# A change to a kernel

A Trainium2 kernel in raw Bass. Each change is traced through the code before it is run; then its result is given, and at the end why.

## The inputs

From the reference program:

~~~python
kernel_name = 'mk_adaln_d1_jaxref_r8_8dd2cb'
~~~

The reference program's inputs, by name, type and shape:

~~~text
L0_attn_feature: float32 [32, 256, 128]
L0_attn_wq_w: float32 [128, 128]
L0_attn_wq_b: float32 [128]
L0_attn_w2_w: float32 [128]
L0_attn_w2_b: float32 [1]
L0_attn_ln_g: float32 [128]
L0_attn_ln_b: float32 [128]
L0_ffn_router_w: float32 [128, 8]
L0_ffn_router_b: float32 [8]
L0_ffn_W1: float32 [8, 128, 512]
L0_ffn_b1: float32 [8, 512]
L0_ffn_W2: float32 [8, 512, 128]
L0_ffn_b2: float32 [8, 128]
L0_c: float32 [32, 128]
L0_wmod: float32 [128, 768]
~~~

## The kernel

This version passes the check below. Parts that the changes do not touch are left out, as marked.

~~~python
from contextlib import ExitStack
import concourse.bass as bass
from concourse import mybir
F32 = mybir.dt.float32
I32 = mybir.dt.int32
U32 = mybir.dt.uint32
ALU = mybir.AluOpType
ACT = mybir.ActivationFunctionType
AX = mybir.AxisListType
B, T, D = 32, 256, 128
W = 64
TB = 16
NBLK = T // TB
NSLOT = W // TB
G, GB = 4, B // 4
E, F = 8, 512
FC = F // 128
TOK = B * TB
NTOK = B * T
NROWT = NBLK * G
NSCAN = NBLK - NSLOT
LN_EPS = 1e-5
NFIRST = B // 4
MASKED = -1e37
TAKEN = -3e38
Q32 = 32
BY_QUADRANT = [g * GB + b8 for b8 in range(GB) for g in range(G)]
BY_QUADRANT_KEYS = [(g * GB + b8, k) for b8 in range(GB) for k in range(2) for g in range(G)]
CHUNKS = ((0, 6, 56), (6, 4, 42), (10, 3, 32), (13, 3, 32))
TILE0 = [sum(c[2] for c in CHUNKS[:n]) for n in range(len(CHUNKS))]
NTILES = sum(c[2] for c in CHUNKS)
MAXB = max(c[1] for c in CHUNKS)
MAXR = G * MAXB
MAXT = max(c[2] for c in CHUNKS)
RING = 8
LEAD = 5
for _blk0, _nb, _nt in CHUNKS:
    assert _nt >= 2 * G * _nb + E - 1
SEGMENTS = ((0, 3, None, 0, None), (3, 7, 0, 14, None), (7, 10, 1, 14, 0), (10, 12, 2, 16, 1))
TAIL = ((3, 32, (10, 11, 12)),)
TICKS = 21
STEP0 = 2
NEXT_Q = STEP0 + 8
STREAMS = {}
# ... lines 45 to 61 left out
def ring_uses(k, q):
    return (k - q + RING - 1) // RING
OUT, HIDDEN, RELU, OUTPUT, DONE = 1, 2, 3, 4, 5
def packed(k):
    return min(k // 2, 8)
CHUNK_USES = {}
WORD0, PACK = {}, {}
NWORDS = _streams()
def adaln_block_kernel(nc, feature, wq_w, wq_b, w2_w, w2_b, ln_g, ln_b, router_w, router_b,
                       W1, b1, W2, b2, c, wmod, out):
    h2_dram = nc.dram_tensor("h2_dram", [NTOK, D], F32, kind="Internal").ap()
    y_dram = nc.dram_tensor("y_dram", [1 + 2 * NTOK + 128 * NTILES + RING, D], F32, kind="Internal").ap()
    with ExitStack() as ctx:
        def sb(name, shape, dtype=F32):
            return ctx.enter_context(nc.sbuf_tensor(name, shape, dtype))
        def sem(name):
            return ctx.enter_context(nc.semaphore(name))
        ps_h = ctx.enter_context(nc.psum_tensor("ps_h", [128, 2, 512], F32))
        ps_y = ctx.enter_context(nc.psum_tensor("ps_y", [128, 512], F32))
        ps_x = ctx.enter_context(nc.psum_tensor("ps_x", [128, 512], F32))
        ps_wide = ctx.enter_context(nc.psum_tensor("ps_wide", [128, 1024], F32))
        ps_scan = ctx.enter_context(nc.psum_tensor("ps_scan", [128, 512], F32))
        ps_epi = ctx.enter_context(nc.psum_tensor("ps_epi", [128, 512], F32))
        x_sb = sb("x_sb", [128, NBLK, G, D])
        h_T = sb("h_T", [128, NBLK, TOK])
        w1_sb = sb("w1_sb", [128, E, F + FC])
        w2_sb = sb("w2_sb", [128, E, FC, D])
        ring_rows = sb("ring_rows", [128, 2, GB, D])
        ring_T = sb("ring_T", [128, B, W])
        q_blk = sb("q_blk", [128, B, Q32])
        score = sb("score", [128, GB, W])
        coef = score[:, :, :].rearrange("p b k -> p (b k)").rearrange("p (l c) -> p l c", c=Q32)
        prob = score
        o_rows = sb("o_rows", [128, GB, D])
        s_T = sb("s_T", [128, GB, 2, Q32])
        r_pad = sb("r_pad", [128, TB + 1, Q32])
        cross = sb("cross", [128, TB + 1, Q32])
        prod = sb("prod", [128, TB + 1, TB])
        wgt = sb("wgt", [128, TB, TB])
        coef_bd = sb("coef_bd", [128, GB, G, Q32])
        own_g = sb("own_g", [128, G])
        v_rows = sb("v_rows", [128, GB, D])
        prob_T = sb("prob_T", [128, GB, 2, Q32])
        mask = sb("mask", [128, NSLOT, W])
        below = sb("below", [128, TB])
        diag = sb("diag", [128, TB])
        unit = sb("unit", [128, 2 * TB - 1])
        ident = sb("ident", [128, 128])
        small = sb("small", [128, 16 * TB])
        m_score, m_old, z_part, z_zero, m_rel = (small[:, 8 * k:8 * k + 8] for k in range(5))
        neg_max = small[:, 64:64 + TB]
        z_inv = small[:, 144:145]
        tmp_r = sb("tmp_r", [128, TB, GB])
        tmp_d = sb("tmp_d", [128, TB, GB])
        col = sb("col", [128, TB + 1])
        gate_T = sb("gate_T", [128, 512])
        y_T = sb("y_T", [128, 512])
        z_sb = sb("z_sb", [128, G, D])
        h2_row = sb("h2_row", [128, G, D])
        h2_T = y_T
        stats = sb("stats", [128, G, 6])
        idle = sb("idle", [128, 1])
        mv = sb("mv", [128, G, 2])
        eps_t = sb("eps_t", [128, NROWT])
        mhalf = sb("mhalf", [128, NROWT])
        rstd = sb("rstd", [128, G])
        nmean = sb("nmean", [128, G])
        nmr = sb("nmr", [128, G])
        minus1 = sb("minus1", [128, G])
# ... lines 131 to 150 left out
        tot_flat = prod[:, :, :].rearrange("p a b -> p (a b)")
        inc_flat = wgt[:, :, :].rearrange("p a b -> p (a b)")
        tiles_e = sb("tiles_e", [128, E])
        tiles_to = sb("tiles_to", [128, E])
# ... lines 155 to 184 left out
        w2_col = sb("w2_col", [128, 1])
        w2b_col = sb("w2b_col", [128, 1])
        mod_T = sb("mod_T", [128, 2, B])
        g_scale = sb("g_scale", [128, G, D])
# ... lines 189 to 245 left out
        s_zg = sem("s_zg")
        s_x1 = sem("s_x1")
        s_lg = sem("s_lg")
        s_rt = sem("s_rt")
        s_etop = sem("s_etop")
        s_q_ps = sem("s_q_ps")
        s_q = sem("s_q")
        s_s_ps = sem("s_s_ps")
        s_sm = sem("s_sm")
        s_cen = sem("s_cen")
        s_ez = sem("s_ez")
        s_p = sem("s_p")
        s_pT = sem("s_pT")
        s_o_ps = sem("s_o_ps")
        s_o = sem("s_o")
        s_r_ps = sem("s_r_ps")
        s_r = sem("s_r")
        s_cross = sem("s_cross")
        s_max = sem("s_max")
        s_e = sem("s_e")
        s_prod = sem("s_prod")
        s_sum = sem("s_sum")
        s_zsum = sem("s_zsum")
        s_col = sem("s_col")
        s_row = sem("s_row")
        s_coef_T = sem("s_coef_T")
        s_coef = sem("s_coef")
        s_v_ps = sem("s_v_ps")
        s_v = sem("s_v")
        s_vT_ps = sem("s_vT_ps")
        s_vT = sem("s_vT")
        s_ring = sem("s_ring")
        s_rows = sem("s_rows")
        s_h2a = sem("s_h2a")
        s_h2r = sem("s_h2r")
        s_h2st = sem("s_h2st")
        s_h2ps = sem("s_h2ps")
# ... lines 283 to 304 left out
        def wait_apart(eng, semaphore, value):
            value = value if isinstance(value, int) else eng.snap(value)
            eng.wait_ge(s_const, 1)
            eng.wait_ge(semaphore, value)
        def load_rows(eng, n):
            eng.dma_start(rows_in[n % 4], feature[4 * n:4 * (n + 1)].rearrange("b (h p) d -> p (b h) d", p=128)
                          ).then_inc(s_x2[n % 4], 16)
        def norm_banks(n):
            return (ps_x, ps_y) if n % 2 == 0 else (ps_scan, ps_epi)
        @block.sync
        def _(sp):
# ... lines 316 to 322 left out
            sp.dma_start(w2_col[:, :], w2_w.rearrange("(d a) -> d a", a=1)).then_inc(s_attn_w, 16)
            sp.dma_start(w2b_col[:, :], w2_b.rearrange("(d a) -> d a", a=1).to_broadcast([128, 1])
                         ).then_inc(s_attn_w, 16)
            sp.dma_start(lng_bc, ln_g.rearrange("(a d) -> a d", a=1).to_broadcast([128, D])).then_inc(s_attn_w, 16)
            sp.dma_start(lnb_bc, ln_b.rearrange("(a d) -> a d", a=1).to_broadcast([128, D])).then_inc(s_attn_w, 16)
            sp.dma_start(rw_sb[:, :], router_w).then_inc(s_router, 16)
            sp.dma_start(rb_sb[:, :], router_b.rearrange("(a e) -> a e", a=1).to_broadcast([128, E])
                         ).then_inc(s_router, 16)
            sp.dma_start(b2_sb[:, :, :], b2.rearrange("(a e) d -> a e d", a=1)).then_inc(s_router, 16)
            for b in range(B):
                g, b8 = b // GB, b % GB
                sp.dma_start(x_sb[TB * b8:TB * (b8 + 1), :, g, :],
                             feature[b].rearrange("(k t) d -> t k d", t=TB)).then_inc(s_x, 16)
# ... lines 336 to 341 left out
            def store_values(s):
                slot = s % NSLOT
                sp.wait_ge(s_v, 2 * s + 2)
                for g in range(G):
                    row = Q32 * g + TB * (slot % 2)
                    sp.dma_start(ring_rows[row:row + TB, slot // 2, :, :],
                                 v_rows[Q32 * g:Q32 * g + TB, :, :]).then_inc(s_ring, 16)
            def store_h2(blk):
                sp.wait_ge(s_h2r, blk + 1)
                sp.dma_start(h2_dram[TOK * blk:TOK * (blk + 1), :].rearrange("(g p) d -> p g d", p=128),
                             h2_row[:, :, :]).then_inc(s_h2st, 16)
            def load_results(blk):
# ... lines 354 to 358 left out
                if blk >= 2:
                    sp.wait_ge(s_out[b], 16 * G * (blk // 2))
                else:
                    sp.wait_ge(s_shift, 1)
                for k in range(2):
# ... lines 364 to 367 left out
            def store_result(blk):
                sp.wait_ge(s_res, blk + 1)
                for g in range(G):
                    sp.dma_start(out[GB * g:GB * (g + 1), TB * blk:TB * (blk + 1), :],
                                 yc[:, blk % 2, 0, g, :]).then_inc(s_out[blk % 2], 16)
            def rows_stored(blocks):
                sp.wait_ge(s_ring, 16 * G * blocks + ROWS0)
                sp.sem_inc(s_rows, 1)
# ... lines 376 to 378 left out
            for s0, s1, _, _, comb in SEGMENTS:
                for s in range(s0, s1):
                    first = None if comb is None else CHUNKS[comb][0] + 2 * (s - s0)
                    if first is not None:
                        load_results(first)
# ... lines 384 to 398 left out
            sp.wait_ge(s_ring, 16 * G * NSCAN + ROWS0)
            sp.wait_ge(s_h2st, 16 * NBLK + SEED)
            for b in range(2):
                sp.wait_ge(s_out[b], 16 * G * (NBLK // 2))
            for q in range(RING):
                sp.wait_ge(s_give[q], 16 * CHUNK_USES[len(CHUNKS) - 1][q] + 16)
        @block.gpsimd
        def _(pool):
            n = [0]
            def order(ins):
                ins.then_inc(s_pool, 1)
                n[0] += 1
                pool.wait_ge(s_pool, n[0])
            order(pool.memset(ident[:, :], 0.0))
            order(pool.affine_select(out=ident[:, :], in_=ident[:, :], compare_op=ALU.not_equal, fill=1.0,
                                     base=0, pattern=[[-1, 128]], channel_multiplier=1))
            pool.sem_inc(s_ident, 1)
            order(pool.memset(mask[:, :, :], 0.0))
            order(pool.memset(below[:, :], 1.0))
            order(pool.memset(diag[:, :], 0.0))
            order(pool.memset(unit[:, :], 0.0))
            order(pool.memset(q_blk[:, :, :], 0.0))
            order(pool.memset(r_pad[:, 0:TB, :], 0.0))
            order(pool.memset(r_pad[:, TB, :], 1.0))
            order(pool.memset(coef_bd[:, :, :, :], 0.0))
            order(pool.memset(own_g[:, :], 0.0))
            for g in range(G):
                order(pool.memset(own_g[Q32 * g:Q32 * g + TB, g:g + 1], 1.0))
            order(pool.memset(eps_t[:, :], LN_EPS))
            order(pool.memset(mhalf[:, :], -0.5))
            order(pool.memset(minus1[:, :], -1.0))
            for e in range(E):
                order(pool.memset(rank_w[:, e:e + 1], float(E - e)))
            for i in range(8):
                order(pool.memset(pow8[:, i:i + 1], float(8 ** i)))
            pool.wait_ge(s_pool, n[0])
            order(pool.memset(unit[:, TB - 1:TB], 1.0))
            for g in range(G):
                rows = slice(Q32 * g, Q32 * (g + 1))
                order(pool.affine_select(out=below[rows, :], in_=below[rows, :], compare_op=ALU.is_gt, fill=0.0,
                                         base=0, pattern=[[-1, TB]], channel_multiplier=1))
                order(pool.affine_select(out=diag[rows, :], in_=diag[rows, :], compare_op=ALU.not_equal, fill=1.0,
                                         base=0, pattern=[[-1, TB]], channel_multiplier=1))
# ... lines 442 to 458 left out
            pool.wait_ge(s_pool, n[0])
            pool.memset(small[:, :], 0.0).then_inc(s_const, 1)
            for k in range(NFIRST):
                tiles = slice(8 * k, 8 * (k + 1))
# ... lines 463 to 468 left out
                if k == 2:
                    pool.wait_ge(s_x, 16 * B)
                    pool.wait_ge(s_pro, PRO_GATES)
                for blk in range(3 * (k - 2), min(3 * (k - 1), NBLK)) if k >= 2 else ():
                    m = pool.tensor_tensor(x_sb[:, blk, :, :], x_sb[:, blk, :, :], g_shift, ALU.add)
            m.then_inc(s_shift, 1)
# ... lines 475 to 477 left out
            def rstd_of(n_th):
                pool.wait_ge(s_mvv, n_th * G)
                pool.tensor_tensor(rstd[:, :], mv[:, :, 1], eps_t[:, 0:G], ALU.add).then_inc(s_var, 1)
                pool.tensor_tensor(nmean[:, :], mv[:, :, 0], minus1[:, :], ALU.mult).then_inc(s_var, 1)
                pool.wait_ge(s_var, 3 * n_th - 1)
                pool.tensor_tensor(rstd[:, :], rstd[:, :], mhalf[:, 0:G], ALU.pow).then_inc(s_var, 1)
                pool.wait_ge(s_var, 3 * n_th)
                pool.tensor_tensor(nmr[:, :], nmean[:, :], rstd[:, :], ALU.mult).then_inc(s_rs, 1)
            taken_by = [None] * RING
            def gather(key, n):
                chunk, k, _, tile0, _ = STREAMS[key]
                blk0, nb, _ = CHUNKS[chunk]
                q = n % k % RING
                if taken_by[q] is not None:
                    pool.wait_ge(s_xTp, taken_by[q] + 1)
                taken_by[q] = tile0 + n
                pool.indirect_dma_start(xg[:, q, :], None, h2_dram[0:TOK * (blk0 + nb), :],
                                        bass.IndirectOffsetOnAxis(take_row[:, tile0 + n:tile0 + n + 1], 0)
                                        ).then_inc(s_xg[q], 16)
            def scatter(key, n):
                _, k, _, tile0, _ = STREAMS[key]
                q = n % k % RING
                pool.wait_ge(s_yo, tile0 + n + 1 + SEED2)
                pool.indirect_dma_start(y_dram, bass.IndirectOffsetOnAxis(give_row[:, tile0 + n:tile0 + n + 1], 0),
                                        y_out[:, q, :], None).then_inc(s_give[q], 16)
            def begin(key):
                pool.wait_ge(s_tabs, STREAMS[key][0] + 1)
                blk0, nb, _ = CHUNKS[STREAMS[key][0]]
                pool.wait_ge(s_h2st, 16 * (blk0 + nb) + SEED)
                for n in range(LEAD):
                    gather(key, n)
            def body(blk, key, it):
                k, times = STREAMS[key][1:3] if key else (0, 0)
                for t in range(TICKS if blk is not None else k + DONE + 1):
                    if blk is not None and t == 1:
                        rstd_of(2 * blk + 1)
                    if blk is not None and t == EPI_NORM - 1:
                        rstd_of(2 * blk + 2)
                    if t < k and it * k + t + LEAD < k * times:
                        gather(key, it * k + t + LEAD)
                    if 0 <= t - DONE < k:
                        scatter(key, it * k + t - DONE)
            for blk in range(NSLOT - 1):
                body(blk, None, 0)
            for n, (s0, s1, chunk, _, _) in enumerate(SEGMENTS):
                key = ("seg", n) if chunk is not None else None
                if key:
                    begin(key)
# ... lines 526 to 532 left out
        def _(act):
            load_rows(act, 1)
            load_rows(act, 3)
            act.wait_ge(s_cond, 48)
            act.activation(c_exp, c_sb, ACT.Exp, scale=-1.0).then_inc(s_cexp, 1)
            act.wait_ge(s_moded, 1)
            for n in range(NFIRST):
                act.wait_ge(s_xt1, n + 1)
                for i in range(8):
                    b, half = 4 * n + i // 2, i % 2
                    m = act.activation(h_T[:, 8 * half:8 * (half + 1), TB * b:TB * (b + 1)],
                                       norm_banks(n)[i // 4][:, 128 * (i % 4):128 * (i % 4 + 1)].rearrange(
                                           "p (k t) -> p k t", t=TB),
                                       ACT.Identity, scale=mod_T[:, 1, b:b + 1], bias=mod_T[:, 0, b:b + 1])
                m.then_inc(s_h, 1)
            act.wait_ge(s_const, 1)
# ... lines 549 to 551 left out
            def tanh_values(blk, slot, done):
                wait_apart(act, s_yT, blk + SEED)
                wait_apart(act, s_vT, done)
                act.activation(gate_T[:, :].rearrange("p (b t) -> p b t", t=TB),
                               ring_T[:, :, bass.ds(slot * TB, TB)], ACT.Tanh).then_inc(s_tanh, 1)
            def scale_attn(blk, groups):
                if 0 in groups:
                    act.wait_ge(s_rs, 2 * blk + 1)
                for g in groups:
                    act.activation(z_sb[:, g, :], ps_epi[:, D * g:D * (g + 1)], ACT.Identity,
                                   scale=rstd[:, g:g + 1], bias=nmr[:, g:g + 1]).then_inc(s_z, 1)
            def normalise(blk, g):
                if g == 0:
                    wait_apart(act, s_rs, 2 * blk + 2)
                act.activation(z_sb[:, g, :], x_sb[:, blk, g, :], ACT.Identity,
                               scale=rstd[:, g:g + 1], bias=nmr[:, g:g + 1]).then_inc(s_xn, 1)
            def h2_cols(blk):
                act.wait_ge(s_h2ps, blk + 1)
                act.activation(h2_T[:, :], ps_epi[:, :], ACT.Copy).then_inc(s_h2, 1)
            def top_exp(blk):
                act.wait_ge(s_rt, blk * N_RT + RT_DTOP)
                act.activation(etop, dtop, ACT.Exp).then_inc(s_etop, 1)
            def queries_out(s):
                act.wait_ge(s_q_ps, s + 1)
                act.activation(q_blk[:, :, 0:TB], ps_scan[:, :].rearrange("p (b t) -> p b t", t=TB), ACT.Identity,
                               scale=w2_col[:, 0:1], bias=wqb_w2[:, 0:1]).then_inc(s_q, 1)
            def window_exp(s):
                act.wait_ge(s_cen, s + 1)
                act.activation(prob[:, :, :], score[:, :, :], ACT.Exp).then_inc(s_p, 1)
            def zero_exp(s):
                act.activation(z_zero, m_old, ACT.Exp, scale=-1.0, bias=w2b_col[:, 0:1]).then_inc(s_ez, 1)
            def old_rows(s):
                act.wait_ge(s_o_ps, s + 1 + SEED)
                act.activation(o_rows[:, :, :], ps_wide[:, :].rearrange("p (b d) -> p b d", d=D),
                               ACT.Copy).then_inc(s_o, 1)
            def values_out(s, half):
                act.wait_ge(s_v_ps, 2 * s + 1 + half)
                if half == 0:
                    act.wait_ge(s_ring, 16 * G * s + ROWS0)
                act.activation(v_rows[:, 4 * half:4 * half + 4, :],
                               ps_wide[:, 512 * half:512 * (half + 1)].rearrange("p (b d) -> p b d", d=D),
                               ACT.Copy).then_inc(s_v, 1)
            def step_exp(s, j):
                act.wait_ge(s_max, s * TB + j + 1)
                act.activation(wgt[:, j, 0:j + 1], cross[:, 0:j + 1, j], ACT.Exp,
                               bias=neg_max[:, j:j + 1]).then_inc(s_e, 1)
            def tile_cols(n, i):
                act.wait_ge(s_xTp, n + i + 1)
                act.wait_ge(s_h1, n + i + 1)
                act.activation(x_T[:, i % 2, :], ps_x[:, 0:128], ACT.Copy).then_inc(s_xT, 1)
            def relu(n, i, f):
                if f == 0:
                    act.wait_ge(s_h1, n + i + 1 + SEED2)
                    act.wait_ge(s_y, n + i + 1)
                m = act.activation(hid[:, i % 2, f, :], ps_h[:, i % 2, 128 * f:128 * (f + 1)], ACT.Relu,
                                   bias=w1_cur[:, i % 3, F + f:F + f + 1])
                if f == FC - 1:
                    m.then_inc(s_hid, 1)
            def tile_out(n, i, used):
                act.wait_ge(s_y, n + i + 1 + SEED2)
                act.wait_ge(s_give[i % RING], 16 * used + 16)
                act.activation(y_out[:, i % RING, :], ps_y[:, 0:128], ACT.Copy).then_inc(s_yo, 1)
            def body(s, blk, done, scan, key, it, n):
                k = STREAMS[key][1] if key else 0
                for t in range(TICKS if blk is not None else k + DONE + 1):
                    if scan:
                        if STEP0 <= t < STEP0 + TB:
# ... lines 619 to 654 left out
            for n, (s0, s1, chunk, k, _) in enumerate(SEGMENTS):
                key = ("seg", n) if chunk is not None else None
                with act.Fori(s0, s1) as s:
                    tile = s * k + (STREAMS[key][3] - s0 * k) if key else 0
                    body(s, s + NSLOT - 1, 2 * s + 2 + SEED2, True, key, s - s0, tile)
            body(None, NBLK - 1, None, False, None, 0, 0)
            for n in range(len(TAIL)):
# ... lines 662 to 664 left out
        def _(pe):
# ... lines 666 to 671 left out
            for n, k in enumerate((0, 1)):
                m = pe.matmul(ps_scan[:, B * n:B * (n + 1)], wmod_sb[:, D * k:D * (k + 1)], c_T,
                              start=True, stop=True)
            m.then_inc(s_mod, 1)
            pe.wait_ge(s_ctrep, 1)
            for dst, k in ((ps_wide[:, 0:512], 2), (ps_wide[:, 512:1024], 5), (ps_h[:, 0, :], 4), (ps_h[:, 1, :], 3)):
                for g in range(G):
                    m = pe.matmul(dst[:, D * g:D * (g + 1)], c_rep[:, g, :],
                                  wmod_sb[:, D * k:D * (k + 1)], start=True, stop=True)
            m.then_inc(s_gprod, 1)
            def transpose_groups(dst, src, sem_done):
                for g in range(G):
                    m = pe.transpose(dst[:, 128 * g:128 * (g + 1)], src[:, 128 * g:128 * (g + 1)], ident[:, :])
                m.then_inc(sem_done, 1)
# ... lines 686 to 695 left out
            for half in range(2):
                if half:
                    pe.wait_ge(s_ring, 1)
                else:
                    pe.wait_ge(s_vT, SEED2)
                    pe.wait_ge(s_pro, PRO_GATES)
                for b in range(B):
                    g, b8 = b // GB, b % GB
                    m = pe.matmul(ps_wide[Q32 * g:Q32 * (g + 1), 128 * b8:128 * (b8 + 1)],
                                  ring_T[:, b, Q32 * half:Q32 * (half + 1)], ident[:, :], start=True, stop=True)
                m.then_inc(s_rows_ps, 1)
            def y_to_rows(blk):
                pe.wait_ge(s_yT, blk + 1 + SEED)
                transpose_groups(ps_epi, y_T, s_ytok)
            def h2_to_cols(blk):
                pe.wait_ge(s_h2r, blk + 1)
                for g in range(G):
                    m = pe.transpose(ps_epi[:, 128 * g:128 * (g + 1)], h2_row[:, g, :], ident[:, :])
                m.then_inc(s_h2ps, 1)
            def logits(blk):
                pe.wait_ge(s_h2, blk + 1)
                for g in range(G):
                    m = pe.matmul(ps_epi[:, E * g:E * (g + 1)], h2_T[:, 128 * g:128 * (g + 1)], rw_sb[:, :],
                                  start=True, stop=True)
                m.then_inc(s_lg, 1)
            def queries(s):
                pe.wait_ge(s_r, s * N_R + SEED)
                pe.matmul(ps_scan[:, :], wq_sb[:, :], h_T[:, (s + NSLOT) % NBLK, :], start=True,
                          stop=True).then_inc(s_q_ps, 1)
            def scores(s):
                pe.wait_ge(s_q, s + 1)
                wait_apart(pe, s_vT, 2 * s + SEED2)
                for b in BY_QUADRANT:
                    g, b8 = b // GB, b % GB
                    m = pe.matmul(ps_scan[Q32 * g:Q32 * (g + 1), W * b8:W * (b8 + 1)], q_blk[:, b, :],
                                  ring_T[:, b, :], start=True, stop=True)
                m.then_inc(s_s_ps, 1)
            def cross_scores(s):
                wait_apart(pe, s_pT, s + 1)
                for b, k in BY_QUADRANT_KEYS:
                        g, b8 = b // GB, b % GB
                        quad = slice(Q32 * g, Q32 * (g + 1))
                        m = pe.matmul(ps_scan[quad, TB * b8:TB * (b8 + 1)], s_T[quad, b8, k, :],
                                      prob_T[quad, b8, k, 0:TB], start=(k == 0), stop=(k == 1))
                m.then_inc(s_r_ps, 1)
            def weigh_old(s):
                wait_apart(pe, s_rows, s + 1)
                for b, k in BY_QUADRANT_KEYS:
                        g, b8 = b // GB, b % GB
                        quad = slice(Q32 * g, Q32 * (g + 1))
                        m = pe.matmul(ps_wide[quad, D * b8:D * (b8 + 1)], prob_T[quad, b8, k, :],
                                      ring_rows[quad, k, b8, :], start=(k == 0), stop=(k == 1))
                m.then_inc(s_o_ps, 1)
            def values_cols(s):
                for half in range(2):
                    wait_apart(pe, s_coef, 2 * s + 1 + half)
                    if half == 0:
                        pe.wait_ge(s_o, s + 1)
                    for b8 in range(4 * half, 4 * half + 4):
                        at = 512 * half + G * TB * (b8 % 4)
                        m = pe.matmul(ps_wide[:, at:at + G * TB], o_rows[:, b8, :],
                                      coef_bd[:, b8, :, 0:TB], start=True, stop=True)
                    m.then_inc(s_vT_ps, 1)
            def values_rows(s, half):
                for b8 in range(4 * half, 4 * half + 4):
                    m = pe.matmul(ps_wide[:, D * b8:D * (b8 + 1)], coef_bd[:, b8, :, :], o_rows[:, b8, :],
                                  start=True, stop=True)
                m.then_inc(s_v_ps, 1)
            def route(n):
# ... lines 765 to 768 left out
                pe.matmul(ps_epi[:, 256:256 + E * nr], ones[:, :], pick[:, 0:nr, :], start=True,
                          stop=True).then_inc(s_rank, 1)
                for m in range(2 * t0, 2 * (t0 + nr)):
                    q, c, r = m // 4, m // 2 % 2, m % 2
# ... lines 773 to 776 left out
            def tile_transpose(n, i, used):
                pe.wait_ge(s_xg[i % RING], 16 * used + 16)
                pe.wait_ge(s_xT, n + i + 1)
                pe.transpose(ps_x[:, 0:128], xg[:, i % RING, :], ident[:, :]).then_inc(s_xTp, 1)
            def tile_hidden(n, i):
                pe.wait_ge(s_xT, n + i + 1 + SEED)
                pe.wait_ge(s_w1c, n + i + 1)
                pe.wait_ge(s_hid, n + i + 1)
                for f in range(FC):
                    m = pe.matmul(ps_h[:, i % 2, 128 * f:128 * (f + 1)], w1_cur[:, i % 3, 128 * f:128 * (f + 1)],
                                  x_T[:, i % 2, :], start=True, stop=True)
                m.then_inc(s_h1, 1)
            def tile_output(n, i, e):
                pe.wait_ge(s_hid, n + i + 1 + SEED2)
                pe.wait_ge(s_yo, n + i + SEED2)
                for f in range(FC):
                    pe.matmul(ps_y[:, 0:128], hid[:, i % 2, f, :], w2_sb[:, e, f, :], start=(f == 0), stop=False)
                pe.matmul(ps_y[:, 0:128], ones[0:1, :], b2_sb[0:1, e, :], start=False, stop=True).then_inc(s_y, 1)
            pe.wait_ge(s_attn_w, 16 * 6)
            pe.wait_ge(s_router, 16 * 3)
# ... lines 797 to 849 left out
        def _(dve):
            n = [0]
            def order(ins):
                ins.then_inc(s_pro, 1)
                n[0] += 1
                dve.wait_ge(s_pro, n[0])
# ... lines 856 to 881 left out
            def first_stats(k):
                dve.wait_ge(s_x2[k % 4], 16 * (k // 4 + 1))
                for i in range(8):
                    m = dve.bn_stats(st_all[:, 8 * k + i, :], rows_in[k % 4][:, i, :])
                m.then_inc(s_st1, 1)
                dve.wait_ge(s_st1, k + 1)
                for i in range(8):
                    m = dve.bn_aggr(mv_all[:, 8 * k + i, :], st_all[:, 8 * k + i, :])
                m.then_inc(s_mv1, 1)
            def first_scale(k):
                dve.wait_ge(s_rstd1, 2 * k + 2)
                for i in range(8):
                    n_th = 8 * k + i
                    m = dve.tensor_scalar(rows_in[k % 4][:, i, :], rows_in[k % 4][:, i, :], mv_all[:, n_th, 0:1],
                                          rstd_all[:, n_th:n_th + 1], ALU.subtract, ALU.mult)
                m.then_inc(s_xn1, 1)
            first_stats(0)
            first_stats(1)
            def clip(dst, src):
                order(dve.tensor_copy(ga_sb, src))
                order(dve.scalar_tensor_tensor(ga_abs, ga_sb, -1.0, ga_sb, ALU.mult, ALU.max))
                order(dve.tensor_scalar(ga_abs, ga_abs, 0.25, None, ALU.max))
                order(dve.tensor_scalar(ga_sgn, ga_sb, 0.0, 2.0, ALU.is_ge, ALU.mult))
                order(dve.scalar_tensor_tensor(dst, ga_sgn, -1.0, ga_abs, ALU.add, ALU.mult))
# ... lines 906 to 933 left out
            def gate_h(blk):
                dve.wait_ge(s_tanh, blk + 1)
                dve.scalar_tensor_tensor(y_T[:, :], gate_T[:, :], 1.0, h_T[:, blk, :], ALU.add,
                                         ALU.mult).then_inc(s_yT, 1)
            def norm_stats(src, n_th):
                for g in range(G):
                    m = dve.bn_stats(stats[:, g, :], src(g))
                m.then_inc(s_st, 1)
                dve.wait_ge(s_st, n_th)
                dve.tensor_copy(idle[:, :], stats[:, G - 1, 0:1])
                for g in range(G):
                    dve.bn_aggr(mv[:, g, :], stats[:, g, :]).then_inc(s_mvv, 1)
            def stats_attn(blk):
                dve.wait_ge(s_ytok, blk + 1)
                norm_stats(lambda g: ps_epi[:, D * g:D * (g + 1)], blk + 1)
# ... lines 949 to 978 left out
            def over_e(v):
                return v.unsqueeze(2).to_broadcast([128, G, E])
            def over_g(v):
                return v.unsqueeze(1).to_broadcast([128, G, E])
            def route_a(blk):
                k = [0]
                def step(ins):
                    ins.then_inc(s_rt, 1)
                    k[0] += 1
                    dve.wait_ge(s_rt, blk * N_RT + k[0])
# ... lines 989 to 1006 left out
                def step(ins, last=False):
                    ins.then_inc(s_rt, 1)
                    k[0] += 1
                    if not last:
                        dve.wait_ge(s_rt, blk * N_RT + k[0])
# ... lines 1012 to 1018 left out
            def route(n):
# ... lines 1020 to 1024 left out
                def step(ins):
                    ins.then_inc(s_route, 1)
                    n_route[0] += 1
                    dve.wait_ge(s_route, n_route[0])
# ... lines 1029 to 1037 left out
                count = pick[:, 0:nr, :].rearrange("p r e -> p (r e)").rearrange("p (e k) -> p e k", e=E)
                step(dve.tensor_tensor(count, inc[:, :, nr - 1:nr].to_broadcast([128, E, nr]),
                                       tile_lim[:, 0:nr].unsqueeze(1).to_broadcast([128, E, nr]), ALU.is_gt))
                step(dve.tensor_reduce(tiles_e[:, :], count, AX.X, ALU.add))
                step(dve.tensor_tensor_scan(tiles_to[:, :], ones[:, 0:E], tiles_e[:, :], 0.0, ALU.mult, ALU.add))
                step(dve.tensor_tensor(base_e[:, :], tiles_to[:, :], tiles_e[:, :], ALU.subtract))
                step(dve.tensor_tensor(inc, inc, tot, ALU.subtract))
                step(dve.scalar_tensor_tensor(inc, base_e[:, :].unsqueeze(2).to_broadcast([128, E, nr]),
                                              128.0, inc, ALU.mult, ALU.add))
                step(dve.tensor_tensor(pick[:, 0:nr, :], rank, inc.rearrange("p e r -> p r e"), ALU.add))
                for k, hot in enumerate((hot1, hot2)):
                    step(dve.tensor_tensor(scratch[k], pick[:, 0:nr, :], hot[:, rows, :], ALU.mult))
                    step(dve.tensor_reduce(slot_f[:, k, 0:nr], scratch[k], AX.X, ALU.add))
                step(dve.tensor_copy(slot_i[:, :, 0:nr], slot_f[:, :, 0:nr]))
                step(dve.tensor_scalar(part_i[:, 0, :, 0:nr], slot_i[:, :, 0:nr], 127, None, ALU.bitwise_and))
# ... lines 1053 to 1056 left out
                for q in range(t0 // 2, (t0 + nr) // 2):
                    two, h = slice(2 * q, 2 * q + 2), q % 2
                    if q >= 2:
                        dve.wait_ge(s_tab, 4 * (q - 1))
                    dve.tensor_tensor(oh_lo[h], iota_q[:, :].unsqueeze(1).unsqueeze(1).to_broadcast([128, 2, 2, 128]),
                                      lo_f[:, :, two].unsqueeze(3).to_broadcast([128, 2, 2, 128]), ALU.is_equal)
                    dve.tensor_tensor(oh_hi[h][:, :, :, 0:nt],
                                      iota_q[:, 0:nt].unsqueeze(1).unsqueeze(1).to_broadcast([128, 2, 2, nt]),
                                      hi_f[:, :, two].unsqueeze(3).to_broadcast([128, 2, 2, nt]),
                                      ALU.is_equal).then_inc(s_hi, 1)
                    dve.wait_ge(s_hi, q + 1)
                    dve.tensor_tensor(oh_hi[h][:, :, :, 0:nt], oh_hi[h][:, :, :, 0:nt],
                                      token1[:, :, two].unsqueeze(3).to_broadcast([128, 2, 2, nt]),
                                      ALU.mult).then_inc(s_oh, 1)
                ends = z_flat[:, 0:nt * (E - 1)].rearrange("p (j e) -> p j e", e=E - 1)
                step(dve.tensor_tensor(ends, iota_q[:, 0:nt].unsqueeze(2).to_broadcast([128, nt, E - 1]),
                                       tiles_to[:, 0:E - 1].unsqueeze(1).to_broadcast([128, nt, E - 1]), ALU.is_ge))
                step(dve.tensor_reduce(exp_f[:, 0:nt], ends, AX.X, ALU.add))
                word0, m, words = PACK[n]
                in_words = exp_f[:, 0:nt].rearrange("p (w i) -> p w i", i=m)
                step(dve.tensor_tensor(in_words, in_words, pow8[:, 0:m].unsqueeze(1).to_broadcast([128, words, m]),
                                       ALU.mult))
                step(dve.tensor_reduce(word_f[:, 0:words], in_words, AX.X, ALU.add))
                step(dve.tensor_copy(experts[:, word0:word0 + words], word_f[:, 0:words]))
                dve.wait_ge(s_tab, 2 * (t0 + nr))
                number, less, second, empty, away = (tab[:, k, 0:nt] for k in range(5))
                step(dve.tensor_copy(number, ps_epi[:, 0:nt]))
                step(dve.tensor_scalar(less, number, -1.0, 0.0, ALU.add, ALU.max))
                step(dve.tensor_scalar(second, number, float(NTOK), -float(NTOK), ALU.is_gt, ALU.mult))
                step(dve.tensor_tensor(take_row[:, tiles], less, second, ALU.add))
# ... lines 1087 to 1092 left out
            def tile_weights(n, i, e):
                wait_apart(dve, s_hid, n + (i if i >= 3 else SEED2))
                dve.tensor_copy(w1_cur[:, i % 3, :], w1_sb[:, e, :]).then_inc(s_w1c, 1)
            def combine(i, blk, b, half):
# ... lines 1097 to 1107 left out
                elif i < 3 * G:
                    dve.tensor_tensor(y1, y1, g_ffn[:, g, :], ALU.mult).then_inc(s_cmb, 1)
                else:
                    m = dve.tensor_tensor(y1, y1, x_sb[:, blk, g, :], ALU.add)
                    m.then_inc(s_cmb if i < 4 * G - 1 else s_res, 1)
            def window_max(s):
                dve.wait_ge(s_s_ps, s + 1)
                dve.scalar_tensor_tensor(score[:, :, :], ps_scan[:, :].rearrange("p (b k) -> p b k", k=W),
                                         w2b_col[:, 0:1],
                                         mask[:, s % NSLOT, :].unsqueeze(1).to_broadcast([128, GB, W]),
                                         ALU.add, ALU.add).then_inc(s_sm, 1)
                dve.wait_ge(s_sm, s * N_SM + 1)
                dve.tensor_reduce(m_score, score[:, :, :], AX.X, ALU.max).then_inc(s_sm, 1)
                dve.wait_ge(s_sm, s * N_SM + 2)
                dve.tensor_scalar(m_old, m_score, w2b_col[:, 0:1], None, ALU.max).then_inc(s_sm, 1)
                dve.wait_ge(s_sm, s * N_SM + 3)
                dve.tensor_tensor(score[:, :, :], score[:, :, :], m_old.unsqueeze(2).to_broadcast([128, GB, W]),
                                  ALU.subtract).then_inc(s_cen, 1)
                dve.transpose(s_T[:, :, :, :].rearrange("p b k i -> p (b k) i"),
                              ps_scan[:, :].rearrange("p (n c) -> p n c", c=Q32))
            def window_sum(s):
                dve.wait_ge(s_p, s + SEED + 1)
                dve.wait_ge(s_o_ps, s + SEED)
                dve.transpose(prob_T[:, :, :, :].rearrange("p b k i -> p (b k) i"),
                              prob[:, :, :].rearrange("p b (k c) -> p (b k) c", c=Q32)).then_inc(s_pT, 1)
                dve.tensor_scalar(m_rel, m_old, w2b_col[:, 0:1], None, ALU.subtract).then_inc(s_sm, 1)
                dve.wait_ge(s_sm, s * N_SM + 4)
                dve.tensor_tensor(tmp_d[:, :, :], diag[:, :].unsqueeze(2).to_broadcast([128, TB, GB]),
                                  m_rel.unsqueeze(1).to_broadcast([128, TB, GB]), ALU.mult).then_inc(s_sm, 1)
                dve.tensor_reduce(z_part, prob[:, :, :], AX.X, ALU.add).then_inc(s_sm, 1)
                dve.wait_ge(s_sm, s * N_SM + 6)
                dve.wait_ge(s_ez, s + 1)
                dve.tensor_tensor(r_pad[:, TB, 0:GB], z_part, z_zero, ALU.add).then_inc(s_sm, 1)
            def build_system(s):
                dve.wait_ge(s_r_ps, s + 1)
                r_v = ps_scan[:, 0:GB * TB].rearrange("p (b j) -> p j b", j=TB)
                dve.tensor_tensor(tmp_r[:, :, :], r_v, below[:, :].unsqueeze(2).to_broadcast([128, TB, GB]),
                                  ALU.mult).then_inc(s_r, 1)
                dve.wait_ge(s_r, s * N_R + SEED + 1)
                dve.wait_ge(s_sm, (s + 1) * N_SM)
                dve.tensor_tensor(r_pad[:, 0:TB, 0:GB], tmp_r[:, :, :], tmp_d[:, :, :], ALU.add).then_inc(s_r, 1)
                dve.wait_ge(s_r, s * N_R + SEED + 2)
                dve.transpose(cross[:, :, :], r_pad[:, :, :]).then_inc(s_r, 1)
                dve.wait_ge(s_r, s * N_R + SEED + 3)
                dve.tensor_copy(cross[:, 0:TB, TB], cross[:, TB, 0:TB]).then_inc(s_cross, 1)
            def step_max(s, j):
                if j == 0:
                    dve.wait_ge(s_cross, s + 1)
                else:
                    dve.wait_ge(s_col, s * TB + j)
                dve.tensor_reduce(neg_max[:, j:j + 1], cross[:, 0:j + 1, j], AX.X, ALU.max,
                                  negate=True).then_inc(s_max, 1)
            def step_mix(s, j, place):
                dve.wait_ge(s_e, s * TB + j + 1)
                if j:
                    dve.wait_ge(s_row, s * TB + j)
                dve.scalar_tensor_tensor(prod[:, TB, 0:j + 1], wgt[:, j, 0:j + 1], 1.0, cross[:, 0:j + 1, TB],
                                         ALU.mult, ALU.mult, accum_out=col[:, TB:TB + 1]).then_inc(s_zsum, 1)
                dve.tensor_tensor(prod[:, 0:TB, 0:j + 1], cross[:, 0:j + 1, 0:TB].rearrange("p l i -> p i l"),
                                  wgt[:, j, 0:j + 1].unsqueeze(1).to_broadcast([128, TB, j + 1]),
                                  ALU.mult).then_inc(s_prod, 1)
                dve.wait_ge(s_zsum, s * TB + j + 1)
                dve.reciprocal(z_inv, col[:, TB:TB + 1]).then_inc(s_sum, 1)
                place(4 * j + 1)
                dve.wait_ge(s_prod, s * TB + j + 1)
                dve.tensor_reduce(col[:, 0:TB], prod[:, 0:TB, 0:j + 1], AX.X, ALU.add).then_inc(s_sum, 1)
                place(4 * j + 2)
                dve.wait_ge(s_sum, 2 * (s * TB + j + 1))
                dve.tensor_scalar(cross[:, j, 0:TB + 1], col[:, :], z_inv, None, ALU.mult).then_inc(s_col, 1)
                place(4 * j + 3)
            def step_row(s, j):
                dve.scalar_tensor_tensor(cross[:, 0:j + 1, j], wgt[:, j, 0:j + 1], z_inv,
                                         unit[:, TB - 1 - j:TB], ALU.mult, ALU.mult).then_inc(s_row, 1)
            def coefficients(s):
                dve.wait_ge(s_row, s * TB + TB)
                dve.transpose(coef[:, :, :], cross[:, 0:TB, :]).then_inc(s_coef_T, 1)
                dve.wait_ge(s_coef_T, s + 1)
                for half in range(2):
                    some = slice(4 * half, 4 * half + 4)
                    dve.tensor_tensor(coef_bd[:, some, :, 0:TB].rearrange("p b g l -> p g b l"),
                                      coef[:, :, some].rearrange("p l b -> p b l").unsqueeze(1).to_broadcast(
                                          [128, G, 4, TB]),
                                      own_g[:, :].unsqueeze(2).unsqueeze(3).to_broadcast([128, G, 4, TB]),
                                      ALU.mult).then_inc(s_coef, 1)
            def values_cols(s, half):
                wait_apart(dve, s_vT_ps, 2 * s + 1 + half)
                some = slice(4 * half, 4 * half + 4)
                dve.tensor_copy(ring_T[:, :, bass.ds((s % NSLOT) * TB, TB)].rearrange(
                                    "p (g b) t -> p g b t", g=G)[:, :, some, :],
                                ps_wide[:, 512 * half:512 * half + 4 * G * TB].rearrange(
                                    "p (b g t) -> p g b t", g=G, t=TB)
                                ).then_inc(s_vT, 1)
# ... lines 1200 to 1203 left out
            def body(s, blk, scan, key, it, n, comb, more=True):
                k = STREAMS[key][1] if key else 0
                m = packed(k)
                words = [dve.value_load(experts[0:1, bass.ds(it * (k // m) + WORD0[key] + w, 1)], min_val=0,
                                        max_val=8 ** m - 1) for w in range(k // m)] if k else []
                def place(p):
                    if blk is not None and p < 4 * TB:
                        epilogue(p, blk)
                    if p % 2 and p // 32 < len(comb):
                        combine(p % 32 // 2, *comb[p // 32])
                for t in range(TICKS if blk is not None else k + DONE):
                    j = t - STEP0
                    if scan and t == 1:
                        window_sum(s)
                    if blk is not None and t == 1:
                        stats_attn(blk)
                    if scan and t == 1:
                        build_system(s)
                    if scan and 0 <= j < TB:
                        step_max(s, j)
                        if j:
                            step_row(s, j - 1)
                        if 0 <= t - OUT < k:
                            i = t - OUT
                            tile_weights(n, i, words[i // m] // 8 ** (i % m) % 8)
                        place(4 * j)
                        step_mix(s, j, place)
                    elif j >= 0 and not scan:
                        for p in range(4):
                            place(4 * j + p)
                    if scan and j == TB:
                        dve.wait_ge(s_col, s * TB + TB)
                        step_row(s, TB - 1)
                        coefficients(s)
                    if blk is not None and j == TB:
                        route_a(blk)
                    if scan and j == TB:
                        values_cols(s, 0)
                        values_cols(s, 1)
                    if blk is not None and j == TB:
                        route_b(blk)
                        if more:
                            gate_h(blk + 1)
                    if scan and j == TB:
                        window_max(s + 1)
                    i = t - OUT
                    if 0 <= i < k and not (scan and 0 <= j < TB):
                        tile_weights(n, i, words[i // m] // 8 ** (i % m) % 8)
            gate_h(0)
            window_max(0)
            with dve.Fori(0, NSLOT - 1) as blk:
                body(None, blk, False, None, 0, 0, ())
            for n, (s0, s1, chunk, k, comb) in enumerate(SEGMENTS):
                key = ("seg", n) if chunk is not None else None
                with dve.Fori(s0, s1) as s:
                    tile = s * k + (STREAMS[key][3] - s0 * k) if key else 0
                    pair = ()
                    if comb is not None:
                        first = CHUNKS[comb][0]
                        assert first % 2 == 0
                        pair = [(s * 2 + (first - 2 * s0 + b), b, s + (first // 2 - s0)) for b in range(2)]
                    body(s, s + NSLOT - 1, True, key, s - s0, tile, pair)
                if n < len(CHUNKS) - 1:
                    route(n)
            body(None, NBLK - 1, False, None, 0, 0, (), more=False)
            route(len(CHUNKS) - 1)
            for n, (_, _, blocks) in enumerate(TAIL):
                key = ("tail", n)
                body(None, None, False, key, 0, STREAMS[key][3], [(blk, blk % 2, blk // 2) for blk in blocks])
            for blk in range(CHUNKS[-1][0], NBLK):
                for i in range(4 * G):
                    combine(i, blk, blk % 2, blk // 2)
SEED = 1
SEED2 = 2
ROWS0 = 2
PRO_SILU, PRO_CT, PRO_GATES = 3, 4, 19
RT_DTOP, N_RT = 13, 16
N_SM, N_R = 7, 3
EPI_NORM = STEP0 + 8
EPI_COLS = STEP0 + 14
EPI_LOGITS = STEP0 + 15
P_SCALE, P_RES, P_STATS, P_AGGR, P_MOD, P_SHIFT = 4, 8, 16, 24, 40, 48
_INS = ['L0_attn_feature', 'L0_attn_wq_w', 'L0_attn_wq_b', 'L0_attn_w2_w', 'L0_attn_w2_b', 'L0_attn_ln_g',
        'L0_attn_ln_b', 'L0_ffn_router_w', 'L0_ffn_router_b', 'L0_ffn_W1', 'L0_ffn_b1', 'L0_ffn_W2',
        'L0_ffn_b2', 'L0_c', 'L0_wmod']
_OUTS = [((32, 256, 128), 'float32')]
def kernel(**inputs):
    import numpy as _np
    import concourse.bacc as _bacc
    from concourse import mybir as _mybir
    from concourse.bass_utils import run_bass_kernel_spmd as _run
    nc = _bacc.Bacc("TRN2", target_bir_lowering=False, num_devices=1)
    arrays, args = {}, []
    for name in _INS:
        a = _np.ascontiguousarray(inputs[name])
        arrays[f"in_{name}_dram"] = a
        args.append(nc.dram_tensor(f"in_{name}_dram", a.shape, _mybir.dt.from_np(a.dtype), kind="ExternalInput").ap())
    for i, (shape, dtype) in enumerate(_OUTS):
        dt = _mybir.dt.from_np(_np.dtype(dtype))
        args.append(nc.dram_tensor(f"out_{i}_dram", shape, dt, kind="ExternalOutput").ap())
# ... lines 1304 to 1308 left out
~~~

## The check

Each version is built for the chip and then run in the instruction-level simulator with its race detector on. The run must end, and the outputs must be finite and agree with the reference within bounds. A version can fail by a data race, a semaphore race, a deadlock, NaN or inf, wrong values, a read of memory that it has not written, or a refusal by the build. The simulator fills memory that was never written with NaN and refuses most reads of bytes that still belong to an earlier tile.

## Change 1, to the kernel above

~~~diff
--- before.py
+++ after.py
@@ -94,8 +94,8 @@
         prob = score
         o_rows = sb("o_rows", [128, GB, D])
         s_T = sb("s_T", [128, GB, 2, Q32])
-        r_pad = sb("r_pad", [128, TB + 1, Q32])
-        cross = sb("cross", [128, TB + 1, Q32])
+        r_pad = sb("r_pad", [128, TB + 2, Q32])
+        cross = sb("cross", [128, TB + 2, Q32])
         prod = sb("prod", [128, TB + 1, TB])
         wgt = sb("wgt", [128, TB, TB])
         coef_bd = sb("coef_bd", [128, GB, G, Q32])
@@ -108,8 +108,8 @@
         unit = sb("unit", [128, 2 * TB - 1])
         ident = sb("ident", [128, 128])
         small = sb("small", [128, 16 * TB])
-        m_score, m_old, z_part, z_zero, m_rel = (small[:, 8 * k:8 * k + 8] for k in range(5))
-        neg_max = small[:, 64:64 + TB]
+        m_score, m_old, z_part, z_zero = (small[:, 8 * k:8 * k + 8] for k in range(4))
+        neg_max = cross[:, TB + 1, 0:TB]
         z_inv = small[:, 144:145]
         tmp_r = sb("tmp_r", [128, TB, GB])
         tmp_d = sb("tmp_d", [128, TB, GB])
@@ -261,7 +261,6 @@
         s_r_ps = sem("s_r_ps")
         s_r = sem("s_r")
         s_cross = sem("s_cross")
-        s_max = sem("s_max")
         s_e = sem("s_e")
         s_prod = sem("s_prod")
         s_sum = sem("s_sum")
@@ -414,12 +413,13 @@
                                      base=0, pattern=[[-1, 128]], channel_multiplier=1))
             pool.sem_inc(s_ident, 1)
             order(pool.memset(mask[:, :, :], 0.0))
-            order(pool.memset(below[:, :], 1.0))
+            order(pool.memset(below[:, :], -1.0))
             order(pool.memset(diag[:, :], 0.0))
             order(pool.memset(unit[:, :], 0.0))
             order(pool.memset(q_blk[:, :, :], 0.0))
             order(pool.memset(r_pad[:, 0:TB, :], 0.0))
             order(pool.memset(r_pad[:, TB, :], 1.0))
+            order(pool.memset(r_pad[:, TB + 1, :], 0.0))
             order(pool.memset(coef_bd[:, :, :, :], 0.0))
             order(pool.memset(own_g[:, :], 0.0))
             for g in range(G):
@@ -592,8 +592,11 @@
                                ps_wide[:, 512 * half:512 * (half + 1)].rearrange("p (b d) -> p b d", d=D),
                                ACT.Copy).then_inc(s_v, 1)
             def step_exp(s, j):
-                act.wait_ge(s_max, s * TB + j + 1)
-                act.activation(wgt[:, j, 0:j + 1], cross[:, 0:j + 1, j], ACT.Exp,
+                if j == 0:
+                    act.wait_ge(s_cross, s + 1)
+                else:
+                    act.wait_ge(s_col, s * N_COL + 2 * j)
+                act.activation(wgt[:, j, 0:j + 1], cross[:, 0:j + 1, j], ACT.Exp, scale=-1.0,
                                bias=neg_max[:, j:j + 1]).then_inc(s_e, 1)
             def tile_cols(n, i):
                 act.wait_ge(s_xTp, n + i + 1)
@@ -1130,10 +1133,12 @@
                 dve.wait_ge(s_o_ps, s + SEED)
                 dve.transpose(prob_T[:, :, :, :].rearrange("p b k i -> p (b k) i"),
                               prob[:, :, :].rearrange("p b (k c) -> p (b k) c", c=Q32)).then_inc(s_pT, 1)
-                dve.tensor_scalar(m_rel, m_old, w2b_col[:, 0:1], None, ALU.subtract).then_inc(s_sm, 1)
+                dve.tensor_scalar(r_pad[:, TB + 1, 0:GB], m_old, -1.0, w2b_col[:, 0:1], ALU.mult, ALU.add
+                                  ).then_inc(s_sm, 1)
                 dve.wait_ge(s_sm, s * N_SM + 4)
                 dve.tensor_tensor(tmp_d[:, :, :], diag[:, :].unsqueeze(2).to_broadcast([128, TB, GB]),
-                                  m_rel.unsqueeze(1).to_broadcast([128, TB, GB]), ALU.mult).then_inc(s_sm, 1)
+                                  r_pad[:, TB + 1, 0:GB].unsqueeze(1).to_broadcast([128, TB, GB]), ALU.mult
+                                  ).then_inc(s_sm, 1)
                 dve.tensor_reduce(z_part, prob[:, :, :], AX.X, ALU.add).then_inc(s_sm, 1)
                 dve.wait_ge(s_sm, s * N_SM + 6)
                 dve.wait_ge(s_ez, s + 1)
@@ -1150,13 +1155,6 @@
                 dve.transpose(cross[:, :, :], r_pad[:, :, :]).then_inc(s_r, 1)
                 dve.wait_ge(s_r, s * N_R + SEED + 3)
                 dve.tensor_copy(cross[:, 0:TB, TB], cross[:, TB, 0:TB]).then_inc(s_cross, 1)
-            def step_max(s, j):
-                if j == 0:
-                    dve.wait_ge(s_cross, s + 1)
-                else:
-                    dve.wait_ge(s_col, s * TB + j)
-                dve.tensor_reduce(neg_max[:, j:j + 1], cross[:, 0:j + 1, j], AX.X, ALU.max,
-                                  negate=True).then_inc(s_max, 1)
             def step_mix(s, j, place):
                 dve.wait_ge(s_e, s * TB + j + 1)
                 if j:
@@ -1174,8 +1172,12 @@
                 place(4 * j + 2)
                 dve.wait_ge(s_sum, 2 * (s * TB + j + 1))
                 dve.tensor_scalar(cross[:, j, 0:TB + 1], col[:, :], z_inv, None, ALU.mult).then_inc(s_col, 1)
+                if j + 1 < TB:
+                    dve.scalar_tensor_tensor(neg_max[:, j + 1:TB], col[:, j + 1:TB], z_inv, neg_max[:, j + 1:TB],
+                                             ALU.mult, ALU.min).then_inc(s_col, 1)
                 place(4 * j + 3)
             def step_row(s, j):
+                dve.wait_ge(s_col, s * N_COL + 2 * j + 1)
                 dve.scalar_tensor_tensor(cross[:, 0:j + 1, j], wgt[:, j, 0:j + 1], z_inv,
                                          unit[:, TB - 1 - j:TB], ALU.mult, ALU.mult).then_inc(s_row, 1)
             def coefficients(s):
@@ -1220,7 +1222,6 @@
                     if scan and t == 1:
                         build_system(s)
                     if scan and 0 <= j < TB:
-                        step_max(s, j)
                         if j:
                             step_row(s, j - 1)
                         if 0 <= t - OUT < k:
@@ -1232,7 +1233,7 @@
                         for p in range(4):
                             place(4 * j + p)
                     if scan and j == TB:
-                        dve.wait_ge(s_col, s * TB + TB)
+                        dve.wait_ge(s_col, (s + 1) * N_COL)
                         step_row(s, TB - 1)
                         coefficients(s)
                     if blk is not None and j == TB:
@@ -1279,6 +1280,7 @@
 PRO_SILU, PRO_CT, PRO_GATES = 3, 4, 19
 RT_DTOP, N_RT = 13, 16
 N_SM, N_R = 7, 3
+N_COL = 2 * TB - 1
 EPI_NORM = STEP0 + 8
 EPI_COLS = STEP0 + 14
 EPI_LOGITS = STEP0 + 15
~~~

### Trace

1. The diff, hunk by hunk.
 - `r_pad` and `cross` grow from 17 to 18 rows of 32 fp32, 128 bytes more each per partition.
 - `m_rel` goes; `neg_max` moves from `small[:, 64:80]` to `cross[:, TB + 1, 0:TB]`.
 - Semaphore `s_max` goes.
 - `below` is filled with -1.0; `r_pad` row 17 gets a Pool memset to 0.
 - `step_exp` waits on `s_cross` or `s_col`, and uses `scale=-1.0`.
 - `window_sum` writes `w2b - m_old` into `r_pad[:, 17, 0:8]` and builds `tmp_d` from it.
 - `step_max` goes; `step_mix` gains a running-min update of `neg_max` with a second `s_col` increment.
 - `step_row` gains an `s_col` wait; the final wait becomes `(s + 1) * N_COL`; `N_COL = 31`.

2. Signs. The old `cross[b, l, i]` held score r for l < i and `m_rel` on the diagonal. `r_pad` element (i, l, b) goes to `cross` (b, l, i) in each 32x32 block. `below` keeps its fill where partition > j and is zero elsewhere, so r is now stored as -r. `tmp_d` is `diag * (w2b - m_old)`, which is `-m_rel`. Both parts are negated alike, and the exponent is `-1.0 * cross + neg_max`, equal to r minus the maximum. Row 17 after the transpose holds `-m_rel[i]` at (b, 17, i), exactly the diagonal term that seeds the minimum. The sign is consistent.

3. Does the running minimum equal the old maximum, negated? Before step j the old code took the max over `cross[0:j+1, j]`: mixed rows 0..j-1 and the diagonal. For j = 0 the seed alone is used: `-m_rel[0]`. After j = 0, columns 1..15 take `min(col * z_inv, neg_max)`, and row 0 of `cross` is the same `col * z_inv`. At j = 7, column 7 has seen rows 0..6 plus its seed. At j = 15 it has seen rows 0..14 plus its seed. `if j + 1 < TB` skips only an empty slice. The values agree, and no exponent exceeds zero beyond rounding.

4. Do the coefficients or the denominator change sign? `step_row` writes `wgt * z_inv * unit`, nonzero only on the diagonal and positive. Column TB is copied from `cross[:, TB, 0:TB]`, which comes from `z_part + z_zero`, untouched by `below`. Negated entries live only in columns i > j until `step_row(i)` overwrites column i through its diagonal, and entries under the diagonal start at zero. The matrix given to `coefficients` is as before.

5. Padding partitions. For b >= 8 in a quadrant, `cross` comes from `r_pad` columns 8..31: zeros in rows 0..15, ones in row 16, and zeros in row 17 by the new memset. Exponent 0 gives weight 1 and a positive sum, so the reciprocal is finite. Without that memset the whole-tile transpose would read memory that was never written; `order(pool.memset(r_pad[:, TB + 1, :], 0.0))` closes it, before `s_const` beside the other `r_pad` memsets. The extra `s_pool` count is absorbed by `n[0]` in the printed Pool code.

6. `window_sum` waits. `window_max` gives `s_sm` 1..3, the new `tensor_scalar` gives 4, `tmp_d` 5, `z_part` 6, `r_pad` row 16 gives 7. `tmp_d` waits for `s * N_SM + 4` before reading the new row. The transpose in `build_system` comes after `wait_ge(s_sm, (s + 1) * N_SM)` and `s_r` +2, so row 17 has landed. The previous transpose's read of row 17 completed before this write, since `s_r` +3 was awaited in trip s-1. The operands are an SBUF input, an immediate and a [128,1] fp32 scalar; the Trainium skill's VectorE page allows either form of scalar operand.

7. `s_col` counts. Step j < 15 increments twice, step 15 once: 15 * 2 + 1 = 31 = `N_COL`. For s = 0: after step 0 the count is 2; `step_exp(1)` waits 2; `step_row(0)` waits 1. Step 7 yields 15 then 16; `step_row(7)` waits 15 and `step_exp(8)` waits 16. Step 15 yields 31; both the final wait and `step_row(15)` ask for 31. For s = 1, `step_row(0)` waits 32 and `step_exp(1)` waits 33. All increments come from one engine, and each intermediate target names one point of its FIFO sequence. There is no semaphore race.

8. Which waits left with `step_max`? VectorE no longer waits directly on `s_cross`, nor on the previous `s_col` before mixing. At j = 0 `step_mix` first waits for `s_e`, and ScalarE incremented it only after `s_cross >= s + 1`. That also covers the tensor copy into column TB and the transpose that wrote row 17. For j >= 1, `step_mix(j)` waits for `s_e` at j+1, and `step_exp(j)` had waited for `s_col` at 2j, the previous `neg_max` update. So the read-modify-write of `neg_max[:, j + 1:TB]` is ordered through ScalarE, with no reliance on queue order. The Trainium skill's VectorE page warns that a same-engine read-after-write needs such a wait; this chain supplies it.

9. Neighbours of the new update. It reads `col` and `z_inv` after `wait_ge(s_sum, 2 * (s * TB + j + 1))`, which covers the reciprocal and the reduce. `accum_out` into `col` was awaited by `s_zsum`. The next step's writes of `col` and `z_inv` follow `s_e`, whose producer waited for this update. `step_row(j)` touches column j, rows 0..j, and waits 2j+1, covering the earlier write of `cross[:, j, 0:17]`; `unit` and `wgt` are ready already.

10. Can ScalarE race with VectorE in `cross`? During `step_exp(j)` ScalarE reads column j, rows 0..j, and row 17 element j. VectorE may be running `step_row(j - 1)`: column j-1, rows 0..j-1. The bytes are disjoint. Updates of `neg_max[j + 1:]` occur only after `s_e` for step j. In the next trip the transpose overwrites all of `cross`, after VectorE passed `s_e` for step 15 and its own `s_coef_T` wait.

11. Deadlock? ScalarE step j needs `s_col` from VectorE step j-1, which is issued before VectorE waits for `s_e` of j. `step_row(j - 1)` needs only the already issued step j-1. There is no cycle.

12. Shapes: `col[:, j + 1:TB]`, `neg_max[:, j + 1:TB]` and the output each hold 15-j elements starting at partition 0. The in-place output matches its input exactly. The transpose covers 18 blocks on both sides. Growth is 256 bytes per partition; the total cannot be formed because allocations are left out. Any use of `below`, `m_rel` or `s_max` in left-out lines, `epilogue` and the rest of ScalarE's `body` among them, cannot be seen.

13. Weighing. No fault is met in the printed lines. The riskiest access is the in-place minimum on `neg_max` in `cross` row 17, with step j-1's write still recent; `act.wait_ge(s_col, s * N_COL + 2 * j)` followed by `dve.wait_ge(s_e, s * TB + j + 1)` closes it. The forecast is a pass, with a small remainder for unseen uses and space.

Verdict before the run: it passes the check (chance of passing: 90 in 100).

### Result

The version passed the check. It also gave the right result on a Trainium2 chip.

## Why change 1 passed

A near version failed with a data race:

~~~text
RaceCondition: Single-core race (core 0)
WRITE(cross) without proper synchronization with prior op WRITE(cross) which is DVE instruction #406, but this WRITE is only synchronized with DVE instructions through #405.
Prior Instruction I-10295 : DVE TensorScalarPtr wait:S[s_sum]>=R[DVE_tmp_10292] out=[dt.float32@cross_set:[[576, 128], [1, 17]]] in=[dt.float32@col_set:[[17, 128], [1, 17]], dt.float32@small_set+144:[[256, 128], [1, 1]]] op0=AluOpType.mult reverse0=False op1=AluOpType.bypass reverse1=False apply_transpose=False is_tensor_scalar_addr=False is_scalar_tensor_tensor=False is_tensor_tensor_scan=False negate_second_output=False  update:S[s_col]++1
[cut]
~~~

From that version to this one:

~~~diff
--- before.py
+++ after.py
@@ -1178,4 +1178,5 @@
                 place(4 * j + 3)
             def step_row(s, j):
+                dve.wait_ge(s_col, s * N_COL + 2 * j + 1)
                 dve.scalar_tensor_tensor(cross[:, 0:j + 1, j], wgt[:, j, 0:j + 1], z_inv,
                                          unit[:, TB - 1 - j:TB], ALU.mult, ALU.mult).then_inc(s_row, 1)
~~~

The easiest place to break is `cross[j, j]`. In `step_mix`, `dve.tensor_scalar(cross[:, j, 0:TB + 1], ...)` writes 17 elements of row j. `step_row(s, j)` then writes `cross[:, 0:j + 1, j]`, whose last element is the same one. The row write leaves a meaningless value on the diagonal, and `step_row` must overwrite it.

Before the change, `step_max` waited on `s_col` ahead of `step_row(s, j - 1)`, and so ordered the pair. The change removes `step_max`. Its replacement is `dve.wait_ge(s_col, s * N_COL + 2 * j + 1)`: step j raises `s_col` first by the row write, to 2j + 1 within the trip, then by the `neg_max` update for j below 15.

The near version lacks only that wait. Its message names the prior write, a `TensorScalarPtr` with output `[1, 17]` of `cross` and `S[s_col]++1`, which is the row write. The later instruction is not printed, but the one line that clears the message stands directly before `step_row`'s write, which overlaps the row write at (j, j). It was synchronized with DVE instructions through #405, one short of #406. The rule comes from the message: issue order on VectorE does not order two overlapping writes.

The `neg_max` read-modify-write is ordered through `s_e`, since `step_exp` waits for count 2j.

The trace in hindsight. The forecast was right. Step 9 decided it: the wait for 2j+1 is "covering the earlier write of `cross[:, j, 0:17]`", though it does not say that element (j, j) is shared, and step 13 ranked the `neg_max` update as riskier. Step 8 is false in "nor on the previous `s_col` before mixing": `step_row(s, j - 1)` precedes `step_mix(s, j, place)` and waits for 2j - 1 in the trip. Step 4 leaves out row 17 in "Negated entries live only in columns i > j": `neg_max` keeps its negated values there in every column, and `step_row` never overwrites them. Its conclusion stands, since `coefficients` transposes only `cross[:, 0:TB, :]`. The counts 31, 32 and 33 in step 7 recount correctly. The pass settles the doubts about space and left-out uses of removed names in step 12.

To carry over. When a removed VectorE block carried a semaphore wait, list the later writes that overlap an earlier write on that engine, down to a single shared element such as a row and a column crossing at the diagonal, and find the wait that now orders each pair.
